# Handling of the final batch tile: a plain last step and epilogue in place of the split early/late Gram path, with its helpers and buffer shapes

A Trainium2 kernel in raw Bass, reviewed for correctness before it was run.

## The reference

~~~python
import numpy as np
import jax
import jax.numpy as jnp
def _softmax(x, axis=-1):
    return jax.nn.softmax(x, axis=axis)
def _gelu(x):
    return jax.nn.gelu(x, approximate=True)
def _silu(x):
    return jax.nn.silu(x)
def _sigmoid(x):
    return jax.nn.sigmoid(x)
def _layernorm(x, axis=-1, eps=1e-05):
    m = jnp.mean(x, axis=axis, keepdims=True)
    v = jnp.var(x, axis=axis, keepdims=True)
    return (x - m) / jnp.sqrt(v + eps)
def _scatter_add(tgt, idx, src, axis=0):
    return tgt.at[idx].add(src)
def _segment_sum(src, seg, n):
    return jax.ops.segment_sum(src, seg, n)
kernel_name = 'mk_dlrm_tower_d1_rec_r8_8c47dd'
def setup_inputs(seed: int=0):
    np.random.seed(seed)
    _w = jnp.asarray
    def _rec_inputs():
        import jax
        import jax.numpy as jnp
        _tk = jax.random.key(seed)
        dense_ctx = jax.random.normal(jax.random.fold_in(_tk, 190), (2048, 16), jnp.float32)
        ids = jnp.stack([jax.random.randint(jax.random.fold_in(_tk, 200 + f), (2048,), 0, v, jnp.int32) for f, v in enumerate([1000, 1000, 1250, 1250, 1000, 1000, 1000, 1000, 1000, 12500, 12500, 1250, 1250, 1250, 1250, 1000, 12500, 1250, 12500, 1000, 1000, 1250, 1000, 1250, 1000, 12500, 12500, 1000, 1250, 12500, 12500, 1000])], axis=1)
        tbl_0 = 0.05 * jax.random.normal(jax.random.fold_in(_tk, 500 + 0), (1000, 256), jnp.float32)
        tbl_1 = 0.05 * jax.random.normal(jax.random.fold_in(_tk, 500 + 1), (1000, 256), jnp.float32)
        tbl_2 = 0.05 * jax.random.normal(jax.random.fold_in(_tk, 500 + 2), (1250, 256), jnp.float32)
        tbl_3 = 0.05 * jax.random.normal(jax.random.fold_in(_tk, 500 + 3), (1250, 256), jnp.float32)
        tbl_4 = 0.05 * jax.random.normal(jax.random.fold_in(_tk, 500 + 4), (1000, 256), jnp.float32)
        tbl_5 = 0.05 * jax.random.normal(jax.random.fold_in(_tk, 500 + 5), (1000, 256), jnp.float32)
        tbl_6 = 0.05 * jax.random.normal(jax.random.fold_in(_tk, 500 + 6), (1000, 256), jnp.float32)
        tbl_7 = 0.05 * jax.random.normal(jax.random.fold_in(_tk, 500 + 7), (1000, 256), jnp.float32)
        tbl_8 = 0.05 * jax.random.normal(jax.random.fold_in(_tk, 500 + 8), (1000, 256), jnp.float32)
        tbl_9 = 0.05 * jax.random.normal(jax.random.fold_in(_tk, 500 + 9), (12500, 256), jnp.float32)
        tbl_10 = 0.05 * jax.random.normal(jax.random.fold_in(_tk, 500 + 10), (12500, 256), jnp.float32)
        tbl_11 = 0.05 * jax.random.normal(jax.random.fold_in(_tk, 500 + 11), (1250, 256), jnp.float32)
        tbl_12 = 0.05 * jax.random.normal(jax.random.fold_in(_tk, 500 + 12), (1250, 256), jnp.float32)
        tbl_13 = 0.05 * jax.random.normal(jax.random.fold_in(_tk, 500 + 13), (1250, 256), jnp.float32)
        tbl_14 = 0.05 * jax.random.normal(jax.random.fold_in(_tk, 500 + 14), (1250, 256), jnp.float32)
        tbl_15 = 0.05 * jax.random.normal(jax.random.fold_in(_tk, 500 + 15), (1000, 256), jnp.float32)
        tbl_16 = 0.05 * jax.random.normal(jax.random.fold_in(_tk, 500 + 16), (12500, 256), jnp.float32)
        tbl_17 = 0.05 * jax.random.normal(jax.random.fold_in(_tk, 500 + 17), (1250, 256), jnp.float32)
        tbl_18 = 0.05 * jax.random.normal(jax.random.fold_in(_tk, 500 + 18), (12500, 256), jnp.float32)
        tbl_19 = 0.05 * jax.random.normal(jax.random.fold_in(_tk, 500 + 19), (1000, 256), jnp.float32)
        tbl_20 = 0.05 * jax.random.normal(jax.random.fold_in(_tk, 500 + 20), (1000, 256), jnp.float32)
        tbl_21 = 0.05 * jax.random.normal(jax.random.fold_in(_tk, 500 + 21), (1250, 256), jnp.float32)
        tbl_22 = 0.05 * jax.random.normal(jax.random.fold_in(_tk, 500 + 22), (1000, 256), jnp.float32)
        tbl_23 = 0.05 * jax.random.normal(jax.random.fold_in(_tk, 500 + 23), (1250, 256), jnp.float32)
        tbl_24 = 0.05 * jax.random.normal(jax.random.fold_in(_tk, 500 + 24), (1000, 256), jnp.float32)
        tbl_25 = 0.05 * jax.random.normal(jax.random.fold_in(_tk, 500 + 25), (12500, 256), jnp.float32)
        tbl_26 = 0.05 * jax.random.normal(jax.random.fold_in(_tk, 500 + 26), (12500, 256), jnp.float32)
        tbl_27 = 0.05 * jax.random.normal(jax.random.fold_in(_tk, 500 + 27), (1000, 256), jnp.float32)
        tbl_28 = 0.05 * jax.random.normal(jax.random.fold_in(_tk, 500 + 28), (1250, 256), jnp.float32)
        tbl_29 = 0.05 * jax.random.normal(jax.random.fold_in(_tk, 500 + 29), (12500, 256), jnp.float32)
        tbl_30 = 0.05 * jax.random.normal(jax.random.fold_in(_tk, 500 + 30), (12500, 256), jnp.float32)
        tbl_31 = 0.05 * jax.random.normal(jax.random.fold_in(_tk, 500 + 31), (1000, 256), jnp.float32)
        _rk = jax.random.fold_in(_tk, 7)
        W_top1 = 0.0441942 * jax.random.normal(jax.random.fold_in(_tk, 801), (512, 512), jnp.float32)
        W_top2 = 0.0441942 * jax.random.normal(jax.random.fold_in(_tk, 802), (512, 256), jnp.float32)
        W_top3 = 0.0625 * jax.random.normal(jax.random.fold_in(_tk, 803), (256, 1), jnp.float32)
        b_top1 = jnp.zeros((512,), jnp.float32)
        b_top2 = jnp.zeros((256,), jnp.float32)
        return (dense_ctx, ids, tbl_0, tbl_1, tbl_2, tbl_3, tbl_4, tbl_5, tbl_6, tbl_7, tbl_8, tbl_9, tbl_10, tbl_11, tbl_12, tbl_13, tbl_14, tbl_15, tbl_16, tbl_17, tbl_18, tbl_19, tbl_20, tbl_21, tbl_22, tbl_23, tbl_24, tbl_25, tbl_26, tbl_27, tbl_28, tbl_29, tbl_30, tbl_31, W_top1, b_top1, W_top2, b_top2, W_top3)
    dense_ctx, ids, tbl_0, tbl_1, tbl_2, tbl_3, tbl_4, tbl_5, tbl_6, tbl_7, tbl_8, tbl_9, tbl_10, tbl_11, tbl_12, tbl_13, tbl_14, tbl_15, tbl_16, tbl_17, tbl_18, tbl_19, tbl_20, tbl_21, tbl_22, tbl_23, tbl_24, tbl_25, tbl_26, tbl_27, tbl_28, tbl_29, tbl_30, tbl_31, W_top1, b_top1, W_top2, b_top2, W_top3 = _rec_inputs()
    def _L0_rec_setup():
        import jax, jax.numpy as jnp
        import numpy as np
        B, N, D = (1024, 32, 256)
        key = jax.random.key(seed)
        x = jax.random.normal(key, (B, N, D), dtype=jnp.float32)
        return {'x': x}
    _L0_rec_all = _L0_rec_setup()
    _L0_rec_in = {k: v for k, v in _L0_rec_all.items() if k in ()}
    del _L0_rec_all
    return {'dense_ctx': dense_ctx, 'ids': ids, 'tbl_0': tbl_0, 'tbl_1': tbl_1, 'tbl_2': tbl_2, 'tbl_3': tbl_3, 'tbl_4': tbl_4, 'tbl_5': tbl_5, 'tbl_6': tbl_6, 'tbl_7': tbl_7, 'tbl_8': tbl_8, 'tbl_9': tbl_9, 'tbl_10': tbl_10, 'tbl_11': tbl_11, 'tbl_12': tbl_12, 'tbl_13': tbl_13, 'tbl_14': tbl_14, 'tbl_15': tbl_15, 'tbl_16': tbl_16, 'tbl_17': tbl_17, 'tbl_18': tbl_18, 'tbl_19': tbl_19, 'tbl_20': tbl_20, 'tbl_21': tbl_21, 'tbl_22': tbl_22, 'tbl_23': tbl_23, 'tbl_24': tbl_24, 'tbl_25': tbl_25, 'tbl_26': tbl_26, 'tbl_27': tbl_27, 'tbl_28': tbl_28, 'tbl_29': tbl_29, 'tbl_30': tbl_30, 'tbl_31': tbl_31, 'W_top1': W_top1, 'b_top1': b_top1, 'W_top2': W_top2, 'b_top2': b_top2, 'W_top3': W_top3}
def reference(dense_ctx, ids, tbl_0, tbl_1, tbl_2, tbl_3, tbl_4, tbl_5, tbl_6, tbl_7, tbl_8, tbl_9, tbl_10, tbl_11, tbl_12, tbl_13, tbl_14, tbl_15, tbl_16, tbl_17, tbl_18, tbl_19, tbl_20, tbl_21, tbl_22, tbl_23, tbl_24, tbl_25, tbl_26, tbl_27, tbl_28, tbl_29, tbl_30, tbl_31, W_top1, b_top1, W_top2, b_top2, W_top3):
    import jax
    import jax.numpy as jnp
    def _L0_rec_ref(x):
        import jax, jax.numpy as jnp
        import numpy as np
        B, N, D = (1024, 32, 256)
        b, n, d = x.shape
        iu, ju = jnp.triu_indices(n, k=1)
        dots = jnp.einsum('bnd,bmd->bnm', x, x)
        return dots[:, iu, ju]
    e = jnp.stack([tbl_0[ids[:, 0]], tbl_1[ids[:, 1]], tbl_2[ids[:, 2]], tbl_3[ids[:, 3]], tbl_4[ids[:, 4]], tbl_5[ids[:, 5]], tbl_6[ids[:, 6]], tbl_7[ids[:, 7]], tbl_8[ids[:, 8]], tbl_9[ids[:, 9]], tbl_10[ids[:, 10]], tbl_11[ids[:, 11]], tbl_12[ids[:, 12]], tbl_13[ids[:, 13]], tbl_14[ids[:, 14]], tbl_15[ids[:, 15]], tbl_16[ids[:, 16]], tbl_17[ids[:, 17]], tbl_18[ids[:, 18]], tbl_19[ids[:, 19]], tbl_20[ids[:, 20]], tbl_21[ids[:, 21]], tbl_22[ids[:, 22]], tbl_23[ids[:, 23]], tbl_24[ids[:, 24]], tbl_25[ids[:, 25]], tbl_26[ids[:, 26]], tbl_27[ids[:, 27]], tbl_28[ids[:, 28]], tbl_29[ids[:, 29]], tbl_30[ids[:, 30]], tbl_31[ids[:, 31]]], axis=1)
    z = _L0_rec_ref(e)
    z = z.reshape(z.shape[0], -1)
    h = jnp.concatenate([z, dense_ctx], axis=1)
    h = jnp.maximum(h @ W_top1 + b_top1, 0.0)
    h = jnp.maximum(h @ W_top2 + b_top2, 0.0)
    y = h @ W_top3
    return y
_drawn_inputs = setup_inputs
def setup_inputs(seed=0):
    import zlib
    import numpy as np
    out = dict(_drawn_inputs(seed))
    spreads = {'b_top1': (0.0, 0.1), 'b_top2': (0.0, 0.1)}
    factors = {}
    for name, (base, spread) in spreads.items():
        noise = np.random.default_rng([zlib.crc32(name.encode()), seed]).standard_normal(out[name].shape)
        drawn = base * np.exp(spread * noise) if base else spread * noise
        out[name] = jnp.asarray(drawn.astype(out[name].dtype))
    for name, factor in factors.items():
        out[name] = (out[name] * factor).astype(out[name].dtype)
    return out
~~~

## The kernel before

This version passed the check below.

~~~python
import concourse.bass as bass
from concourse import mybir
from contextlib import ExitStack
P = 128
D_HALVES = 2
QUAD = 4
CHUNK = 8
BUFFERS = 2
DMA = 16
SELECTED = (27, 31)
SELECT_CHUNKS = 8
def squares(fields):
    first, side = 0, fields // 2
    while side:
        yield first, side
        first += fields // 2 * side
        side //= 2
def rows_of_w1(fields, features):
    rows = []
    for _, side in squares(fields):
        for b in range(fields // 2 // side):
            for i in range(2 * b * side, (2 * b + 1) * side):
                for j in range((2 * b + 1) * side, (2 * b + 2) * side):
                    rows.append(i * (fields - 1) - i * (i - 1) // 2 + j - i - 1)
    return rows + list(range(len(rows), features))
def build(nc, dense_ctx, ids, ids_by_field, table_row_numbers, tables, w1, b1, w2, b2, w3, y):
    f32, i32, u32, f32r = mybir.dt.float32, mybir.dt.int32, mybir.dt.uint32, mybir.dt.float32r
    ALU, ACT = mybir.AluOpType, mybir.ActivationFunctionType
    batch, fields = ids.shape
    width = tables[0].shape[1]
    ctx_width = dense_ctx.shape[1]
    h1, h2 = w1.shape[1], w2.shape[1]
    pairs_of_fields = fields * (fields - 1) // 2
    features = pairs_of_fields + ctx_width
    tiles = batch // P
    chunks = fields // CHUNK
    quads = CHUNK // QUAD
    groups = P // QUAD
    firsts = fields - 1
    early = fields - CHUNK
    bank_groups = 4
    gram_fills = groups // bank_groups
    gram_fills_each = gram_fills // 2
    k1, m1, m2 = features // P, h1 // P, h2 // P
    assert width == D_HALVES * P and features == k1 * P and fields == groups == P // QUAD
    assert chunks == 4 and m1 == 4 and m2 == 2 and tiles % BUFFERS == 0
    pair_cols = BUFFERS * P
    select_rows = tables[SELECTED[0]].shape[0] // SELECT_CHUNKS
    assert all(tables[f].shape[0] == SELECT_CHUNKS * select_rows for f in SELECTED) and select_rows <= P
    def gathered(c, q):
        return [f for f in range(c * CHUNK + q * QUAD, c * CHUNK + (q + 1) * QUAD) if f not in SELECTED]
    TURN, LAYER1, LAYER2, LAYER3 = 1, 2, 3, 4
    FILLS = (LAYER3, LAYER2)
    with ExitStack() as ctx:
        def sbuf(name, shape, dt=f32):
            return ctx.enter_context(nc.sbuf_tensor(name, shape, dt))
        def psum(name, shape):
            return ctx.enter_context(nc.psum_tensor(name, shape, f32))
        def sem(name):
            return ctx.enter_context(nc.semaphore(name))
        ids_sb = sbuf("ids_sb", [P, BUFFERS, fields], i32)
        rows = [sbuf(f"rows{c}", [P, CHUNK, width]) for c in range(chunks)]
        emb_t = [sbuf(f"emb_t{u}", [P, D_HALVES, P, fields]) for u in range(BUFFERS)]
        dots = sbuf("dots", [P, fields, groups])
        dots_t = sbuf("dots_t", [P, (fields + 1) * fields])
        packed = sbuf("packed", [P, features])
        feat_t = sbuf("feat_t", [P, k1, P])
        hid1_t = sbuf("hid1_t", [P, m1, P])
        hid2_t = sbuf("hid2_t", [P, m2, P])
        y_sb = sbuf("y_sb", [P, BUFFERS])
        w1_sb = sbuf("w1_sb", [P, k1, h1])
        w2_sb = sbuf("w2_sb", [P, m1, h2])
        w3_sb = sbuf("w3_sb", [P, m2])
        b1_sb = sbuf("b1_sb", [P, m1])
        b2_sb = sbuf("b2_sb", [P, m2])
        ident = sbuf("ident", [P, P])
        n_sel = len(SELECTED)
        sel_raw = emb_t[1][0:select_rows].rearrange("p h s f -> p (h s f)")[
            :, 0:n_sel * SELECT_CHUNKS * width].rearrange("p (n c w) -> p n c w", n=n_sel, c=SELECT_CHUNKS)
        sel_high = sbuf("sel_high", [select_rows, n_sel, SELECT_CHUNKS, width], f32r)
        sel_low = sbuf("sel_low", [select_rows, n_sel, SELECT_CHUNKS, width], f32r)
        sel_ids = sbuf("sel_ids", [select_rows, n_sel, pair_cols], i32)
        onehot = sbuf("onehot", [select_rows, n_sel, SELECT_CHUNKS, pair_cols], f32r)
        row_numbers = sbuf("row_numbers", [select_rows, SELECT_CHUNKS])
        tr_ps = [[psum(f"tr_ps{h}{q}", [P, QUAD, P]) for q in range(quads)] for h in range(D_HALVES)]
        gram_ps = [psum(f"gram_ps{k}", [P, bank_groups * P]) for k in range(2)]
        def gram_out(k, columns, in_bank=bank_groups):
            return gram_ps[k][:, 0:in_bank * columns].rearrange("p (g n) -> p g n", g=in_bank)
        mlp_ps = gram_ps
        sel_ps = [psum(f"sel_ps{n}", [P, D_HALVES, pair_cols]) for n in range(n_sel)]
        ids_loaded = [sem(f"ids_loaded{u}") for u in range(BUFFERS)]
        rows_loaded = [[sem(f"rows_loaded{c}{q}") for q in range(quads)] for c in range(chunks)]
        tables_loaded = sem("tables_loaded")
        tables_high = sem("tables_high")
        tables_split = sem("tables_split")
        sel_ids_loaded = sem("sel_ids_loaded")
        onehot_built = sem("onehot_built")
        selected = sem("selected")
        selected_copied = sem("selected_copied")
        weights_loaded = sem("weights_loaded")
        ctx_loaded = sem("ctx_loaded")
        ident_filled = sem("ident_filled")
        ident_ready = sem("ident_ready")
        transposed = [sem(f"transposed{h}") for h in range(D_HALVES)]
        emb_copied = [sem(f"emb_copied{h}") for h in range(D_HALVES)]
        dots_spread = sem("dots_spread")
        packed_ready = [sem(f"packed_ready{k}") for k in range(2)]
        gram_done = [sem(f"gram_done{k}") for k in range(2)]
        dots_copied = [sem(f"dots_copied{k}") for k in range(2)]
        mlp_done = [sem(f"mlp_done{k}") for k in range(2)]
        mlp_copied = [sem(f"mlp_copied{k}") for k in range(2)]
        y_stored = sem("y_stored")
        pool_let_go = sem("pool_let_go")
        pe_let_go = sem("pe_let_go")
        def wait(eng, s, value):
            if not (isinstance(value, int) and value <= 0):
                eng.wait_ge(s, value)
        block = ctx.enter_context(nc.Block())
        @block.sync
        def _(sp):
            def load_ids(t, u):
                sp.dma_start(ids_sb[:, u, :], ids[bass.ds(t * P, P), :]).then_inc(ids_loaded[u], DMA)
            def reload_ids(t, u):
                sp.wait_ge(transposed[1], (t - BUFFERS + 1) * chunks * quads)
                load_ids(t, u)
            def load_ctx(t):
                if not isinstance(t, int) or t > 0:
                    sp.wait_ge(mlp_done[1], (t - 1) * FILLS[1] + TURN)
                sp.dma_start(packed[:, pairs_of_fields:], dense_ctx[bass.ds(t * P, P), :]).then_inc(ctx_loaded, DMA)
            def store_y(p):
                sp.wait_ge(mlp_copied[0], (p + 1) * BUFFERS * FILLS[0])
                with nc.allow_non_contiguous_dma(reason="the results, a word per sample"):
                    sp.dma_start(y[bass.ds(p * BUFFERS * P, BUFFERS * P), :].rearrange("(u p) o -> p (u o)", p=P),
                                 y_sb[:]).then_inc(y_stored, DMA)
            def load_sel_ids(p):
                wait(sp, onehot_built, p)
                for n, f in enumerate(SELECTED):
                    sp.dma_start(sel_ids[:, n, :], ids_by_field[f:f + 1, bass.ds(p * pair_cols, pair_cols)]
                                 .to_broadcast([select_rows, pair_cols])).then_inc(sel_ids_loaded, DMA)
            load_ids(0, 0)
            load_sel_ids(0)
            for n, f in enumerate(SELECTED):
                sp.dma_start(sel_raw[:, n], tables[f].rearrange("(c p) w -> p c w", p=select_rows)
                             ).then_inc(tables_loaded, DMA)
            sp.dma_start(row_numbers[:], table_row_numbers).then_inc(tables_loaded, DMA)
            load_ids(1, 1)
            sp.dma_start(w1_sb[:], w1.rearrange("(k p) n -> p k n", p=P)).then_inc(weights_loaded, DMA)
            sp.dma_start(w2_sb[:], w2.rearrange("(k p) n -> p k n", p=P)).then_inc(weights_loaded, DMA)
            with nc.allow_non_contiguous_dma(reason="columns of a few hundred words, once"):
                sp.dma_start(w3_sb[:], w3.rearrange("(k p) o -> p (k o)", p=P)).then_inc(weights_loaded, DMA)
                sp.dma_start(b1_sb[:], b1.rearrange("(k p) -> p k", p=P)).then_inc(weights_loaded, DMA)
                sp.dma_start(b2_sb[:], b2.rearrange("(k p) -> p k", p=P)).then_inc(weights_loaded, DMA)
            load_ctx(0)
            load_sel_ids(1)
            reload_ids(2, 0)
            load_ctx(1)
            with sp.Fori(1, tiles // BUFFERS - 1) as p:
                t = p * BUFFERS
                reload_ids(t + 1, 1)
                load_sel_ids(p + 1)
                load_ctx(t)
                store_y(p - 1)
                reload_ids(t + 2, 0)
                load_ctx(t + 1)
            reload_ids(tiles - 1, 1)
            load_ctx(tiles - 2)
            store_y(tiles // BUFFERS - 2)
            load_ctx(tiles - 1)
            store_y(tiles // BUFFERS - 1)
            sp.wait_ge(y_stored, DMA * (tiles // BUFFERS))
        @block.gpsimd
        def _(pool):
            def gather_chunk(p, u, c):
                t = p * BUFFERS + u
                if c == 0:
                    pool.wait_ge(ids_loaded[u], (p + 1) * DMA)
                wait(pool, transposed[1], ((t - 1) * chunks + c + 1) * quads
                     if not isinstance(t, int) or t > 0 else 0)
                pool.sem_inc(pool_let_go, 1)
                for q in range(quads):
                    for f in gathered(c, q):
                        pool.indirect_dma_start(
                            out=rows[c][:, f - c * CHUNK, :], out_offset=None, in_=tables[f],
                            in_offset=bass.IndirectOffsetOnAxis(ap=ids_sb[:, u, f:f + 1].bitcast(u32), axis=0),
                        ).then_inc(rows_loaded[c][q], DMA)
            gather_chunk(0, 0, 0)
            nc.gpsimd.memset(ident[:], 1.0).then_inc(ident_filled, 1)
            pool.wait_ge(ident_filled, 1)
            nc.gpsimd.affine_select(out=ident[:], in_=ident[:], compare_op=ALU.is_equal, fill=0.0, base=0,
                                    pattern=[[-1, P]], channel_multiplier=1).then_inc(ident_ready, 1)
            for c in range(1, chunks):
                gather_chunk(0, 0, c)
            for c in range(chunks):
                gather_chunk(0, 1, c)
            with pool.Fori(1, tiles // BUFFERS) as p:
                for u in range(BUFFERS):
                    for c in range(chunks):
                        gather_chunk(p, u, c)
        @block.tensor
        def _(pe):
            def transpose_quad(t, u, c, q):
                pe.wait_ge(rows_loaded[c][q], (t + 1) * len(gathered(c, q)) * DMA)
                for h in range(D_HALVES):
                    wait(pe, emb_copied[h], (t * chunks + c) * quads + q - quads + 1)
                    for f in gathered(c, q):
                        j = f - c * CHUNK
                        last = nc.tensor.transpose(tr_ps[h][q][:, j - q * QUAD, :], rows[c][:, j, h * P:(h + 1) * P],
                                                   ident[:])
                    last.then_inc(transposed[h], 1)
            def products(t, u, fill, moving, in_bank=bank_groups):
                columns = QUAD * (moving.stop - moving.start)
                for g in range(in_bank):
                    s = (fill * in_bank + g) * QUAD
                    for h in range(D_HALVES):
                        four = emb_t[u][:, h, s:s + QUAD, :]
                        last = nc.tensor.matmul(gram_out(fill % 2, columns, in_bank)[:, g, :],
                                                four.rearrange("p s f -> p (s f)"), four[:, :, moving],
                                                start=(h == 0), stop=(h == D_HALVES - 1))
                last.then_inc(gram_done[fill % 2], 1)
            def gram(t, u, part, moving=slice(0, firsts)):
                for fill in (2 * part, 2 * part + 1):
                    if fill == 0:
                        here = chunks if moving.stop == firsts else moving.stop // CHUNK
                        for h in range(D_HALVES):
                            pe.wait_ge(emb_copied[h], (t * chunks + here) * quads)
                        if u == 0:
                            pe.wait_ge(selected_copied, t // BUFFERS + 1)
                    if part == 0:
                        wait(pe, mlp_copied[fill % 2], t * FILLS[fill % 2])
                    else:
                        wait(pe, dots_copied[fill % 2], t * gram_fills_each + part)
                    products(t, u, fill, moving)
            def gram_late(t, u):
                for h in range(D_HALVES):
                    pe.wait_ge(emb_copied[h], (t + 1) * chunks * quads)
                for fill in range(2):
                    pe.wait_ge(dots_copied[fill], (t + 1) * gram_fills_each)
                    products(t, u, fill, slice(early, fields), groups // 2)
            def all_copied(t, fills):
                for k in range(2):
                    wait(pe, mlp_copied[k], t * FILLS[k] + min(fills, FILLS[k]))
            def turn(t):
                all_copied(t, 0)
                for k in range(2):
                    pe.wait_ge(packed_ready[k], t + 1)
                pe.wait_ge(ctx_loaded, (t + 1) * DMA)
                for i in range(k1):
                    k, j = i * 2 // k1, i % (k1 // 2)
                    last = nc.tensor.transpose(mlp_ps[k][:, j * P:(j + 1) * P], packed[:, i * P:(i + 1) * P], ident[:])
                    if j == k1 // 2 - 1:
                        last.then_inc(mlp_done[k], 1)
            def layer1(t):
                all_copied(t, TURN)
                for m in range(m1):
                    k = m * 2 // m1
                    at = (m % (m1 // 2)) * P
                    for i in range(k1):
                        last = nc.tensor.matmul(mlp_ps[k][:, at:at + P], w1_sb[:, i, m * P:(m + 1) * P],
                                                feat_t[:, i, :], start=(i == 0), stop=(i == k1 - 1))
                    if m % (m1 // 2) == m1 // 2 - 1:
                        last.then_inc(mlp_done[k], 1)
            def layer2(t):
                all_copied(t, LAYER1)
                for m in range(m2):
                    for i in range(m1):
                        last = nc.tensor.matmul(mlp_ps[m][:, 0:P], w2_sb[:, i, m * P:(m + 1) * P],
                                                hid1_t[:, i, :], start=(i == 0), stop=(i == m1 - 1))
                    last.then_inc(mlp_done[m], 1)
            def layer3(t):
                all_copied(t, LAYER2)
                for i in range(m2):
                    last = nc.tensor.matmul(mlp_ps[0][:, 0:1], hid2_t[:, i, :], w3_sb[:, i:i + 1],
                                            start=(i == 0), stop=(i == m2 - 1))
                last.then_inc(mlp_done[0], 1)
            def select(p, h, part):
                if h == 0 and part == 0:
                    pe.wait_ge(onehot_built, p + 1)
                    wait(pe, selected_copied, p)
                for n in range(n_sel):
                    for c in range(part * SELECT_CHUNKS // 4, (part + 1) * SELECT_CHUNKS // 4):
                        for table in (sel_high, sel_low):
                            last = nc.tensor.matmul(sel_ps[n][:, h, :], table[:, n, c, h * P:(h + 1) * P],
                                                    onehot[:, n, c, :], start=(c == 0 and table is sel_high),
                                                    stop=(c == SELECT_CHUNKS - 1 and table is sel_low))
                if h == D_HALVES - 1 and part == 3:
                    last.then_inc(selected, 1)
            def step(t, u, pair):
                o = 1 - u
                h = o
                gram(t - 1, o, 0)
                gram(t - 1, o, 1)
                transpose_quad(t, u, 0, 0)
                transpose_quad(t, u, 0, 1)
                gram(t - 1, o, 2)
                gram(t - 1, o, 3)
                transpose_quad(t, u, 1, 0)
                transpose_quad(t, u, 1, 1)
                select(pair, h, 0)
                select(pair, h, 1)
                turn(t - 1)
                if u == 0:
                    select(pair, h, 2)
                    select(pair, h, 3)
                    layer1(t - 1)
                    transpose_quad(t, u, 2, 0)
                else:
                    transpose_quad(t, u, 2, 0)
                    layer1(t - 1)
                    select(pair, h, 2)
                layer2(t - 1)
                transpose_quad(t, u, 2, 1)
                transpose_quad(t, u, 3, 0)
                layer3(t - 1)
                transpose_quad(t, u, 3, 1)
                if u == 1:
                    select(pair, h, 3)
            def last_step(t, u):
                o = 1 - u
                gram(t - 1, o, 0)
                gram(t - 1, o, 1)
                transpose_quad(t, u, 0, 0)
                transpose_quad(t, u, 0, 1)
                gram(t - 1, o, 2)
                gram(t - 1, o, 3)
                transpose_quad(t, u, 1, 0)
                transpose_quad(t, u, 1, 1)
                turn(t - 1)
                transpose_quad(t, u, 2, 0)
                layer1(t - 1)
                transpose_quad(t, u, 2, 1)
                layer2(t - 1)
                layer3(t - 1)
                for part in range(4):
                    gram(t, u, part, slice(0, early))
                transpose_quad(t, u, 3, 0)
                transpose_quad(t, u, 3, 1)
                gram_late(t, u)
                for stage in (turn, layer1, layer2, layer3):
                    stage(t)
            pe.wait_ge(ident_ready, 1)
            for c in range(chunks):
                for q in range(quads):
                    transpose_quad(0, 0, c, q)
                if c == 1:
                    pe.wait_ge(tables_split, 1)
                if c > 1:
                    for part in range(4):
                        select(0, c - 2, part)
            pe.wait_ge(weights_loaded, 5 * DMA)
            step(1, 1, 1)
            with pe.Fori(1, tiles // BUFFERS - 1) as p:
                step(p * BUFFERS, 0, p)
                step(p * BUFFERS + 1, 1, p + 1)
            step(tiles - 2, 0, tiles // BUFFERS - 1)
            last_step(tiles - 1, 1)
        def copies(eng, who, copy, bias_relu):
            def emb_copy(t, u, c, q):
                fs = gathered(c, q)
                j, n = fs[0] % QUAD, len(fs)
                eng.wait_ge(transposed[who], (t * chunks + c) * quads + q + 1)
                copy(emb_t[u][:, who, :, fs[0]:fs[0] + n].rearrange("p (g s) f -> p f s g", s=QUAD),
                     tr_ps[who][q][:, j:j + n, :].rearrange("p f (s g) -> p f s g", s=QUAD)
                     ).then_inc(emb_copied[who], 1)
            def dots_copy(t, part, moving=slice(0, firsts)):
                fill = 2 * part + who
                eng.wait_ge(gram_done[who], t * gram_fills_each + part + 1)
                blocks(moving, fill, bank_groups)
            def dots_copy_late(t):
                eng.wait_ge(gram_done[who], (t + 1) * gram_fills_each + 1)
                blocks(slice(early, fields), who, groups // 2)
            def blocks(moving, fill, in_bank):
                n = moving.stop - moving.start
                for s in range(QUAD):
                    own = slice(s * fields, (s + 1) * fields)
                    of_fill = dots[own, moving, fill * in_bank:(fill + 1) * in_bank]
                    last = copy(of_fill.rearrange("p f g -> p g f"),
                                gram_out(who, QUAD * n, in_bank)[own, :, s * n:(s + 1) * n])
                last.then_inc(dots_copied[who], 1)
            def stage_done(t, fills):
                eng.wait_ge(mlp_done[who], t * FILLS[who] + fills)
            def spread(t, late=0):
                if who == 0:
                    for k in range(2):
                        eng.wait_ge(dots_copied[k], (t + 1) * gram_fills_each + late)
                    n = firsts + late
                    nc.vector.transpose(dots_t[:, 0:n * fields], dots[:, 0:n, :].rearrange("p f g -> p (f g)")
                                        ).then_inc(dots_spread, 1)
            def pack_copy(t):
                eng.wait_ge(dots_spread, t + 1)
                for first, side in squares(fields):
                    if (side == fields // 2) == (who == 1):
                        count = fields // 2 // side
                        seen = dots_t[:].rearrange("p (b x) -> p b x", b=count)[:, :, 0:side * fields]
                        seen = seen.rearrange("p b (i j) -> p b i j", j=fields)[:, :, :, side:2 * side]
                        to = packed[:, first:first + count * side * side]
                        last = copy(to.rearrange("p (b i j) -> p b i j", b=count, j=side), seen)
                last.then_inc(packed_ready[who], 1)
            def pack_copy_late(t):
                eng.wait_ge(dots_spread, t + 1)
                by_fields = dots_t[:, 0:fields * fields].rearrange("p (i j) -> p i j", j=fields)
                for first, side in squares(fields):
                    if (side == fields // 2) == (who == 1):
                        count = fields // 2 // side
                        square = packed[:, first:first + count * side * side].rearrange(
                            "p (b i j) -> p b i j", b=count, j=side)
                        seen = dots_t[:].rearrange("p (b x) -> p b x", b=count)[:, :, 0:side * fields]
                        seen = seen.rearrange("p b (i j) -> p b i j", j=fields)[:, :, :, side:2 * side]
                        if side == fields // 2:
                            copy(square[:, 0, :, 0:early - side], seen[:, 0, :, 0:early - side])
                            last = copy(square[:, 0, :, early - side:],
                                        by_fields[:, early:, 0:side].rearrange("p j i -> p i j"))
                        elif side == CHUNK:
                            copy(square[:, 0], seen[:, 0])
                            last = copy(square[:, 1], by_fields[:, early:, early - side:early].rearrange("p j i -> p i j"))
                        else:
                            last = copy(square, seen)
                last.then_inc(packed_ready[who], 1)
            def turn_copy(t):
                stage_done(t, TURN)
                half = slice(who * k1 // 2, (who + 1) * k1 // 2)
                copy(feat_t[:, half, :], mlp_ps[who][:, 0:k1 // 2 * P].rearrange("p (k s) -> p k s", s=P)
                     ).then_inc(mlp_copied[who], 1)
            def layer1_copy(t):
                stage_done(t, LAYER1)
                for j in range(m1 // 2):
                    m = who * m1 // 2 + j
                    last = bias_relu(hid1_t[:, m, :], mlp_ps[who][:, j * P:(j + 1) * P], b1_sb[:, m:m + 1])
                last.then_inc(mlp_copied[who], 1)
            def layer2_copy(t):
                stage_done(t, LAYER2)
                bias_relu(hid2_t[:, who, :], mlp_ps[who][:, 0:P], b2_sb[:, who:who + 1]).then_inc(mlp_copied[who], 1)
            def layer3_copy(t, u):
                if who == 0:
                    stage_done(t, LAYER3)
                    if u == 0:
                        wait(eng, y_stored, t // BUFFERS * DMA)
                    copy(y_sb[:, u:u + 1], mlp_ps[0][:, 0:1]).then_inc(mlp_copied[0], 1)
            def selection(p):
                if who == 1:
                    eng.wait_ge(selected, p + 1)
                    for n, f in enumerate(SELECTED):
                        for u in range(BUFFERS):
                            last = copy(emb_t[u][:, :, :, f].rearrange("p h (g s) -> p h s g", s=QUAD),
                                        sel_ps[n][:, :, u * P:(u + 1) * P].rearrange("p h (s g) -> p h s g", s=QUAD))
                    last.then_inc(selected_copied, 1)
                elif not (isinstance(p, int) and p == tiles // BUFFERS - 1):
                    build_onehot(p + 1)
            def build_onehot(p):
                eng.wait_ge(sel_ids_loaded, (p + 1) * n_sel * DMA)
                wait(eng, selected, p)
                for n in range(n_sel):
                    for c in range(SELECT_CHUNKS):
                        last = nc.vector.tensor_scalar(onehot[:, n, c, :], sel_ids[:, n, :],
                                                       row_numbers[:, c:c + 1], None, ALU.is_equal)
                last.then_inc(onehot_built, 1)
            def step(t, u, pair):
                o = 1 - u
                dots_copy(t - 1, 0)
                dots_copy(t - 1, 1)
                emb_copy(t, u, 0, 0)
                emb_copy(t, u, 0, 1)
                dots_copy(t - 1, 2)
                dots_copy(t - 1, 3)
                spread(t - 1)
                if who == 0:
                    pack_copy(t - 1)
                emb_copy(t, u, 1, 0)
                if who == 1:
                    pack_copy(t - 1)
                emb_copy(t, u, 1, 1)
                turn_copy(t - 1)
                if u == 0:
                    selection(pair)
                if u == 0:
                    layer1_copy(t - 1)
                emb_copy(t, u, 2, 0)
                if u == 1:
                    layer1_copy(t - 1)
                layer2_copy(t - 1)
                emb_copy(t, u, 2, 1)
                emb_copy(t, u, 3, 0)
                layer3_copy(t - 1, o)
                emb_copy(t, u, 3, 1)
            def last_step(t, u):
                o = 1 - u
                dots_copy(t - 1, 0)
                dots_copy(t - 1, 1)
                emb_copy(t, u, 0, 0)
                emb_copy(t, u, 0, 1)
                dots_copy(t - 1, 2)
                dots_copy(t - 1, 3)
                spread(t - 1)
                if who == 0:
                    pack_copy(t - 1)
                emb_copy(t, u, 1, 0)
                if who == 1:
                    pack_copy(t - 1)
                emb_copy(t, u, 1, 1)
                turn_copy(t - 1)
                emb_copy(t, u, 2, 0)
                layer1_copy(t - 1)
                emb_copy(t, u, 2, 1)
                layer2_copy(t - 1)
                layer3_copy(t - 1, o)
                for part in range(4):
                    dots_copy(t, part, slice(0, early))
                emb_copy(t, u, 3, 0)
                emb_copy(t, u, 3, 1)
                dots_copy_late(t)
                spread(t, late=1)
                pack_copy_late(t)
                for stage in (turn_copy, layer1_copy, layer2_copy):
                    stage(t)
                layer3_copy(t, u)
            if who == 0:
                eng.wait_ge(tables_loaded, (n_sel + 1) * DMA)
                copy(sel_high[:], sel_raw).then_inc(tables_high, 1)
                eng.wait_ge(tables_high, 1)
                nc.vector.tensor_tensor(sel_low[:], sel_raw, sel_high[:].bitcast(f32), ALU.subtract
                                        ).then_inc(tables_split, 1)
                build_onehot(0)
            for c in range(chunks):
                for q in range(quads):
                    emb_copy(0, 0, c, q)
            if who == 1:
                eng.wait_ge(tables_split, 1)
            selection(0)
            eng.wait_ge(weights_loaded, 5 * DMA)
            step(1, 1, 1)
            with eng.Fori(1, tiles // BUFFERS - 1) as p:
                step(p * BUFFERS, 0, p)
                step(p * BUFFERS + 1, 1, p + 1)
            step(tiles - 2, 0, tiles // BUFFERS - 1)
            last_step(tiles - 1, 1)
        @block.vector
        def _(dve):
            copies(dve, 0, nc.vector.tensor_copy,
                   lambda out, x, bias: nc.vector.tensor_scalar(out, x, bias, 0.0, ALU.add, ALU.max))
        @block.scalar
        def _(act):
            copies(act, 1, nc.scalar.copy,
                   lambda out, x, bias: nc.scalar.activation(out, x, ACT.Relu, bias=bias))
def kernel(**inputs):
    import numpy as np
    import concourse.bacc as bacc
    from concourse.bass_utils import run_bass_kernel_spmd
    nc = bacc.Bacc("TRN2", target_bir_lowering=False, num_devices=1)
    arrays, aps = {}, {}
    for name, a in list(inputs.items()):
        a = np.ascontiguousarray(a)
        inputs[name] = a
    inputs["ids_by_field"] = np.ascontiguousarray(inputs["ids"].T)
    rows = inputs[f"tbl_{SELECTED[0]}"].shape[0] // SELECT_CHUNKS
    inputs["table_row_numbers"] = np.arange(rows * SELECT_CHUNKS, dtype=np.float32).reshape(SELECT_CHUNKS, rows).T.copy()
    inputs["W_top1"] = inputs["W_top1"][rows_of_w1(inputs["ids"].shape[1], inputs["W_top1"].shape[0])]
    for name, a in inputs.items():
        arrays[f"in_{name}"] = a
        aps[name] = nc.dram_tensor(f"in_{name}", a.shape, mybir.dt.from_np(a.dtype), kind="ExternalInput").ap()
    batch, fields = inputs["ids"].shape
    y = nc.dram_tensor("out_y", (batch, 1), mybir.dt.float32, kind="ExternalOutput").ap()
    build(nc, aps["dense_ctx"], aps["ids"], aps["ids_by_field"], aps["table_row_numbers"], [aps[f"tbl_{f}"] for f in range(fields)],
          aps["W_top1"], aps["b_top1"], aps["W_top2"], aps["b_top2"], aps["W_top3"], y)
    r = run_bass_kernel_spmd(nc, [arrays], core_ids=[0])
    return r.results[0]["out_y"]
~~~

## The change

The kernel gathers 32 embeddings per sample, forms pairwise dot products on TensorE, packs them and runs a three-layer MLP, pipelined one tile behind the gathers. This version drops the special path that computed the last tile's Gram matrix in two pieces. The last tile instead goes through the ordinary `step` with `pair` set to `None`, which skips the one-hot selection and places layers 2 and 3 later among the transposes. A plain epilogue of Gram, spread, pack and MLP follows, and `dots` shrinks to the 31 rows that are used.

~~~diff
--- before.py
+++ after.py
@@ -36,9 +36,8 @@
     chunks = fields // CHUNK
     quads = CHUNK // QUAD
     groups = P // QUAD
     firsts = fields - 1
-    early = fields - CHUNK
     bank_groups = 4
     gram_fills = groups // bank_groups
     gram_fills_each = gram_fills // 2
     k1, m1, m2 = features // P, h1 // P, h2 // P
@@ -60,9 +59,9 @@
             return ctx.enter_context(nc.semaphore(name))
         ids_sb = sbuf("ids_sb", [P, BUFFERS, fields], i32)
         rows = [sbuf(f"rows{c}", [P, CHUNK, width]) for c in range(chunks)]
         emb_t = [sbuf(f"emb_t{u}", [P, D_HALVES, P, fields]) for u in range(BUFFERS)]
-        dots = sbuf("dots", [P, fields, groups])
+        dots = sbuf("dots", [P, firsts, groups])
         dots_t = sbuf("dots_t", [P, (fields + 1) * fields])
         packed = sbuf("packed", [P, features])
         feat_t = sbuf("feat_t", [P, k1, P])
         hid1_t = sbuf("hid1_t", [P, m1, P])
@@ -83,10 +82,10 @@
         onehot = sbuf("onehot", [select_rows, n_sel, SELECT_CHUNKS, pair_cols], f32r)
         row_numbers = sbuf("row_numbers", [select_rows, SELECT_CHUNKS])
         tr_ps = [[psum(f"tr_ps{h}{q}", [P, QUAD, P]) for q in range(quads)] for h in range(D_HALVES)]
         gram_ps = [psum(f"gram_ps{k}", [P, bank_groups * P]) for k in range(2)]
-        def gram_out(k, columns, in_bank=bank_groups):
-            return gram_ps[k][:, 0:in_bank * columns].rearrange("p (g n) -> p g n", g=in_bank)
+        gram_out = [gram_ps[k][:, 0:bank_groups * QUAD * firsts].rearrange("p (g n) -> p g n", g=bank_groups)
+                    for k in range(2)]
         mlp_ps = gram_ps
         sel_ps = [psum(f"sel_ps{n}", [P, D_HALVES, pair_cols]) for n in range(n_sel)]
         ids_loaded = [sem(f"ids_loaded{u}") for u in range(BUFFERS)]
         rows_loaded = [[sem(f"rows_loaded{c}{q}") for q in range(quads)] for c in range(chunks)]
@@ -206,37 +205,27 @@
                         j = f - c * CHUNK
                         last = nc.tensor.transpose(tr_ps[h][q][:, j - q * QUAD, :], rows[c][:, j, h * P:(h + 1) * P],
                                                    ident[:])
                     last.then_inc(transposed[h], 1)
-            def products(t, u, fill, moving, in_bank=bank_groups):
-                columns = QUAD * (moving.stop - moving.start)
-                for g in range(in_bank):
-                    s = (fill * in_bank + g) * QUAD
-                    for h in range(D_HALVES):
-                        four = emb_t[u][:, h, s:s + QUAD, :]
-                        last = nc.tensor.matmul(gram_out(fill % 2, columns, in_bank)[:, g, :],
-                                                four.rearrange("p s f -> p (s f)"), four[:, :, moving],
-                                                start=(h == 0), stop=(h == D_HALVES - 1))
-                last.then_inc(gram_done[fill % 2], 1)
-            def gram(t, u, part, moving=slice(0, firsts)):
+            def gram(t, u, part):
                 for fill in (2 * part, 2 * part + 1):
                     if fill == 0:
-                        here = chunks if moving.stop == firsts else moving.stop // CHUNK
                         for h in range(D_HALVES):
-                            pe.wait_ge(emb_copied[h], (t * chunks + here) * quads)
+                            pe.wait_ge(emb_copied[h], (t + 1) * chunks * quads)
                         if u == 0:
                             pe.wait_ge(selected_copied, t // BUFFERS + 1)
                     if part == 0:
                         wait(pe, mlp_copied[fill % 2], t * FILLS[fill % 2])
                     else:
                         wait(pe, dots_copied[fill % 2], t * gram_fills_each + part)
-                    products(t, u, fill, moving)
-            def gram_late(t, u):
-                for h in range(D_HALVES):
-                    pe.wait_ge(emb_copied[h], (t + 1) * chunks * quads)
-                for fill in range(2):
-                    pe.wait_ge(dots_copied[fill], (t + 1) * gram_fills_each)
-                    products(t, u, fill, slice(early, fields), groups // 2)
+                    for g in range(bank_groups):
+                        s = (fill * bank_groups + g) * QUAD
+                        for h in range(D_HALVES):
+                            four = emb_t[u][:, h, s:s + QUAD, :]
+                            last = nc.tensor.matmul(gram_out[fill % 2][:, g, :], four.rearrange("p s f -> p (s f)"),
+                                                    four[:, :, 0:firsts],
+                                                    start=(h == 0), stop=(h == D_HALVES - 1))
+                    last.then_inc(gram_done[fill % 2], 1)
             def all_copied(t, fills):
                 for k in range(2):
                     wait(pe, mlp_copied[k], t * FILLS[k] + min(fills, FILLS[k]))
             def turn(t):
@@ -272,8 +261,10 @@
                     last = nc.tensor.matmul(mlp_ps[0][:, 0:1], hid2_t[:, i, :], w3_sb[:, i:i + 1],
                                             start=(i == 0), stop=(i == m2 - 1))
                 last.then_inc(mlp_done[0], 1)
             def select(p, h, part):
+                if p is None:
+                    return
                 if h == 0 and part == 0:
                     pe.wait_ge(onehot_built, p + 1)
                     wait(pe, selected_copied, p)
                 for n in range(n_sel):
@@ -306,38 +297,22 @@
                 else:
                     transpose_quad(t, u, 2, 0)
                     layer1(t - 1)
                     select(pair, h, 2)
-                layer2(t - 1)
-                transpose_quad(t, u, 2, 1)
-                transpose_quad(t, u, 3, 0)
-                layer3(t - 1)
-                transpose_quad(t, u, 3, 1)
+                if pair is None:
+                    transpose_quad(t, u, 2, 1)
+                    transpose_quad(t, u, 3, 0)
+                    layer2(t - 1)
+                    transpose_quad(t, u, 3, 1)
+                    layer3(t - 1)
+                else:
+                    layer2(t - 1)
+                    transpose_quad(t, u, 2, 1)
+                    transpose_quad(t, u, 3, 0)
+                    layer3(t - 1)
+                    transpose_quad(t, u, 3, 1)
                 if u == 1:
                     select(pair, h, 3)
-            def last_step(t, u):
-                o = 1 - u
-                gram(t - 1, o, 0)
-                gram(t - 1, o, 1)
-                transpose_quad(t, u, 0, 0)
-                transpose_quad(t, u, 0, 1)
-                gram(t - 1, o, 2)
-                gram(t - 1, o, 3)
-                transpose_quad(t, u, 1, 0)
-                transpose_quad(t, u, 1, 1)
-                turn(t - 1)
-                transpose_quad(t, u, 2, 0)
-                layer1(t - 1)
-                transpose_quad(t, u, 2, 1)
-                layer2(t - 1)
-                layer3(t - 1)
-                for part in range(4):
-                    gram(t, u, part, slice(0, early))
-                transpose_quad(t, u, 3, 0)
-                transpose_quad(t, u, 3, 1)
-                gram_late(t, u)
-                for stage in (turn, layer1, layer2, layer3):
-                    stage(t)
             pe.wait_ge(ident_ready, 1)
             for c in range(chunks):
                 for q in range(quads):
                     transpose_quad(0, 0, c, q)
@@ -351,40 +326,36 @@
             with pe.Fori(1, tiles // BUFFERS - 1) as p:
                 step(p * BUFFERS, 0, p)
                 step(p * BUFFERS + 1, 1, p + 1)
             step(tiles - 2, 0, tiles // BUFFERS - 1)
-            last_step(tiles - 1, 1)
+            step(tiles - 1, 1, None)
+            for c in range(chunks):
+                gram(tiles - 1, 1, c)
+            for stage in (turn, layer1, layer2, layer3):
+                stage(tiles - 1)
         def copies(eng, who, copy, bias_relu):
             def emb_copy(t, u, c, q):
                 fs = gathered(c, q)
                 j, n = fs[0] % QUAD, len(fs)
                 eng.wait_ge(transposed[who], (t * chunks + c) * quads + q + 1)
                 copy(emb_t[u][:, who, :, fs[0]:fs[0] + n].rearrange("p (g s) f -> p f s g", s=QUAD),
                      tr_ps[who][q][:, j:j + n, :].rearrange("p f (s g) -> p f s g", s=QUAD)
                      ).then_inc(emb_copied[who], 1)
-            def dots_copy(t, part, moving=slice(0, firsts)):
+            def dots_copy(t, part):
                 fill = 2 * part + who
                 eng.wait_ge(gram_done[who], t * gram_fills_each + part + 1)
-                blocks(moving, fill, bank_groups)
-            def dots_copy_late(t):
-                eng.wait_ge(gram_done[who], (t + 1) * gram_fills_each + 1)
-                blocks(slice(early, fields), who, groups // 2)
-            def blocks(moving, fill, in_bank):
-                n = moving.stop - moving.start
                 for s in range(QUAD):
                     own = slice(s * fields, (s + 1) * fields)
-                    of_fill = dots[own, moving, fill * in_bank:(fill + 1) * in_bank]
-                    last = copy(of_fill.rearrange("p f g -> p g f"),
-                                gram_out(who, QUAD * n, in_bank)[own, :, s * n:(s + 1) * n])
+                    of_fill = dots[own, :, fill * bank_groups:(fill + 1) * bank_groups]
+                    last = copy(of_fill.rearrange("p f g -> p g f"), gram_out[who][own, :, s * firsts:(s + 1) * firsts])
                 last.then_inc(dots_copied[who], 1)
             def stage_done(t, fills):
                 eng.wait_ge(mlp_done[who], t * FILLS[who] + fills)
-            def spread(t, late=0):
+            def spread(t):
                 if who == 0:
                     for k in range(2):
-                        eng.wait_ge(dots_copied[k], (t + 1) * gram_fills_each + late)
-                    n = firsts + late
-                    nc.vector.transpose(dots_t[:, 0:n * fields], dots[:, 0:n, :].rearrange("p f g -> p (f g)")
+                        eng.wait_ge(dots_copied[k], (t + 1) * gram_fills_each)
+                    nc.vector.transpose(dots_t[:, 0:firsts * fields], dots[:].rearrange("p f g -> p (f g)")
                                         ).then_inc(dots_spread, 1)
             def pack_copy(t):
                 eng.wait_ge(dots_spread, t + 1)
                 for first, side in squares(fields):
@@ -393,28 +364,8 @@
                         seen = dots_t[:].rearrange("p (b x) -> p b x", b=count)[:, :, 0:side * fields]
                         seen = seen.rearrange("p b (i j) -> p b i j", j=fields)[:, :, :, side:2 * side]
                         to = packed[:, first:first + count * side * side]
                         last = copy(to.rearrange("p (b i j) -> p b i j", b=count, j=side), seen)
-                last.then_inc(packed_ready[who], 1)
-            def pack_copy_late(t):
-                eng.wait_ge(dots_spread, t + 1)
-                by_fields = dots_t[:, 0:fields * fields].rearrange("p (i j) -> p i j", j=fields)
-                for first, side in squares(fields):
-                    if (side == fields // 2) == (who == 1):
-                        count = fields // 2 // side
-                        square = packed[:, first:first + count * side * side].rearrange(
-                            "p (b i j) -> p b i j", b=count, j=side)
-                        seen = dots_t[:].rearrange("p (b x) -> p b x", b=count)[:, :, 0:side * fields]
-                        seen = seen.rearrange("p b (i j) -> p b i j", j=fields)[:, :, :, side:2 * side]
-                        if side == fields // 2:
-                            copy(square[:, 0, :, 0:early - side], seen[:, 0, :, 0:early - side])
-                            last = copy(square[:, 0, :, early - side:],
-                                        by_fields[:, early:, 0:side].rearrange("p j i -> p i j"))
-                        elif side == CHUNK:
-                            copy(square[:, 0], seen[:, 0])
-                            last = copy(square[:, 1], by_fields[:, early:, early - side:early].rearrange("p j i -> p i j"))
-                        else:
-                            last = copy(square, seen)
                 last.then_inc(packed_ready[who], 1)
             def turn_copy(t):
                 stage_done(t, TURN)
                 half = slice(who * k1 // 2, (who + 1) * k1 // 2)
@@ -475,44 +426,20 @@
                     layer1_copy(t - 1)
                 emb_copy(t, u, 2, 0)
                 if u == 1:
                     layer1_copy(t - 1)
-                layer2_copy(t - 1)
-                emb_copy(t, u, 2, 1)
-                emb_copy(t, u, 3, 0)
-                layer3_copy(t - 1, o)
-                emb_copy(t, u, 3, 1)
-            def last_step(t, u):
-                o = 1 - u
-                dots_copy(t - 1, 0)
-                dots_copy(t - 1, 1)
-                emb_copy(t, u, 0, 0)
-                emb_copy(t, u, 0, 1)
-                dots_copy(t - 1, 2)
-                dots_copy(t - 1, 3)
-                spread(t - 1)
-                if who == 0:
-                    pack_copy(t - 1)
-                emb_copy(t, u, 1, 0)
-                if who == 1:
-                    pack_copy(t - 1)
-                emb_copy(t, u, 1, 1)
-                turn_copy(t - 1)
-                emb_copy(t, u, 2, 0)
-                layer1_copy(t - 1)
-                emb_copy(t, u, 2, 1)
-                layer2_copy(t - 1)
-                layer3_copy(t - 1, o)
-                for part in range(4):
-                    dots_copy(t, part, slice(0, early))
-                emb_copy(t, u, 3, 0)
-                emb_copy(t, u, 3, 1)
-                dots_copy_late(t)
-                spread(t, late=1)
-                pack_copy_late(t)
-                for stage in (turn_copy, layer1_copy, layer2_copy):
-                    stage(t)
-                layer3_copy(t, u)
+                if pair is None:
+                    emb_copy(t, u, 2, 1)
+                    emb_copy(t, u, 3, 0)
+                    layer2_copy(t - 1)
+                    emb_copy(t, u, 3, 1)
+                    layer3_copy(t - 1, o)
+                else:
+                    layer2_copy(t - 1)
+                    emb_copy(t, u, 2, 1)
+                    emb_copy(t, u, 3, 0)
+                    layer3_copy(t - 1, o)
+                    emb_copy(t, u, 3, 1)
             if who == 0:
                 eng.wait_ge(tables_loaded, (n_sel + 1) * DMA)
                 copy(sel_high[:], sel_raw).then_inc(tables_high, 1)
                 eng.wait_ge(tables_high, 1)
@@ -530,9 +457,14 @@
             with eng.Fori(1, tiles // BUFFERS - 1) as p:
                 step(p * BUFFERS, 0, p)
                 step(p * BUFFERS + 1, 1, p + 1)
             step(tiles - 2, 0, tiles // BUFFERS - 1)
-            last_step(tiles - 1, 1)
+            step(tiles - 1, 1, None)
+            for c in range(4):
+                dots_copy(tiles - 1, c)
+            for stage in (spread, pack_copy, turn_copy, layer1_copy, layer2_copy):
+                stage(tiles - 1)
+            layer3_copy(tiles - 1, 1)
         @block.vector
         def _(dve):
             copies(dve, 0, nc.vector.tensor_copy,
                    lambda out, x, bias: nc.vector.tensor_scalar(out, x, bias, 0.0, ALU.add, ALU.max))
~~~

## The check

The check is the build for the chip, then a run in the instruction-level simulator with its race detector on. The run must end, and the outputs must be finite and agree with the reference within bounds. The ways it can end:

A. it passes
B. a data race: two accesses to the same memory (SBUF, PSUM or DRAM) that nothing orders, a PSUM bank conflict among them
C. a semaphore race: a wait that different increments can meet, or an increment or clear that is not ordered with a wait and can change what the wait sees
D. deadlock or hang: instructions wait on each other for ever, whether the build finds the cycle, the simulator stops, or the run times out
E. NaN or inf turns up in an output or on the way
F. wrong values: finite, but they differ from the reference by more than the check allows
G. a read of memory that was never written or still holds another tile's data, or an access out of bounds
H. the build refuses the kernel: no space, an operand or instruction that the hardware rules do not allow, or a check of the builder such as low-precision accumulation
I. the chip stops the program with an error

## The review, before the run

The sizes are 16 tiles, 4 chunks of 2 quads, 8 Gram fills per tile (4 per bank), `FILLS = (4, 3)` and `firsts = 31`. Loop trips cover tiles 2 to 13. Tiles 1, 14 and 15 are straight-line steps.

**Order in `step(15, 1, None)`, the greatest deadlock risk.** After `turn(14)`, PE issues T(2,0), layer1, T(2,1), T(3,0), layer2, T(3,1), layer3. DVE and ACT issue emb(2,0), layer1_copy, emb(2,1), emb(3,0), layer2_copy, emb(3,1), layer3_copy.
- The transpose with index n waits for `emb_copied` ≥ n−1, so T(3,0) needs emb(2,0) and T(3,1) needs emb(2,1). Both copies precede anything that depends on a later PE instruction.
- layer2 waits for `mlp_copied` 58 and 44, which layer1_copy supplies. layer3 waits for 59 and 45, which layer2_copy supplies.
- Both sides branch on the same `pair is None`, so the orders agree and no cycle forms.

**Skipped selection.** `select` returns on `None`, so the waits on `onehot_built` and `selected_copied` are not made there. `selection` runs only when `u == 0`, so it never sees `None`. Pair 7 is finished in step 14. `gram(14, 0, 0)` waits for `selected_copied` ≥ 8, and that copy filled fields 27 and 31 of both `emb_t` buffers. The epilogue `gram(15, 1, 0)` is later on the same PE queue, so it needs no wait of its own.

**Epilogue counts.**
- `gram(15,1,0)` waits for `emb_copied` ≥ 128, which is 16 × 8. It also waits for `mlp_copied` ≥ 60 and 45, exactly the totals after tile 14.
- Parts 1 to 3 wait for `dots_copied` ≥ 61, 62 and 63. The copies wait for `gram_done` ≥ 61 to 64. Each fill has one copy.
- `spread(15)` waits for 64 on both `dots_copied` semaphores. `pack_copy` waits for `dots_spread` ≥ 16.
- `turn(15)` waits for `packed_ready` ≥ 16 and `ctx_loaded` ≥ 256. `packed_ready` also implies that both Gram banks have been read out before `turn` overwrites them.
- `mlp_copied[0]` ends at 64, the value `store_y(7)` waits for.

**SyncE against the new tail.** `store_y(6)` needs 56 and supplies `y_stored` 112, which `layer3_copy(14, 0)` requires. `load_ctx(15)` needs `mlp_done[1]` ≥ 43, reached by `turn(14)`. Neither depends on anything behind it.

**Buffer reuse.**
- `dots`: the writes for tile 15 follow `gram_done`, which follows `turn(14)`, `packed_ready` and `spread(14)`.
- `dots_t`: `spread(15)` waits for ACT's last dots copy, which follows ACT's `pack_copy(14)`.
- `packed`: tile 15's `pack_copy` writes follow tile 15's Gram, which is behind `turn(14)` on PE.
- `feat_t`, `hid1_t` and `hid2_t` are rewritten only after `mlp_done` of the next stage, behind their last PE readers.
- `emb_t[1]`: `gram(13,1)` is behind PE's tile-15 transposes, and nothing writes the buffer during `gram(15,1)`.

**Shapes.** `gram_out[k]` is [128, 4, 124], matching the 4 × 31 moving columns, and 496 words fit one 2 KiB bank. A dots block is [32, 4, 31] on both sides. The spread covers 31 × 32 = 992 columns on both sides. Packing reads rows up to 30: for side 1, block 15, the offset is 66·15+1 = 991, and for side 2 the largest is 959. No unwritten column of `dots_t` is touched.

**PSUM.** The allocation is still eight banks: four transpose, two Gram/MLP and two selection. Each accumulation group in a Gram bank closes before the next `start`, so the clearing of bits over a whole bank, which the Trainium skill's PSUM page describes, harms nothing.

**Leftovers.** No remaining code uses `early`, `gram_late`, `blocks` or `late`. The register expression `(t + 1) * chunks * quads` equals the old wait value. Precision and operand dtypes are unchanged.

The place that deserves the least trust is the reordered tail of `step` under `pair is None`, because three queues must agree there. Traced with numbers, they do.

A 95%, B 1%, C 0.5%, D 1.5%, E 0.3%, F 0.7%, G 0.4%, H 0.5%, I 0.1%.

Forecast: A.

## The result

The version passed the check.

## Why

The build and the simulator run with the race detector ended well, with outputs inside the bounds. The orders below are read from the code; no run isolates any one of them.

**The tail of `step(15, 1, None)`.** PE issues layer1, T(2,1), T(3,0), layer2, T(3,1), layer3. Each copier issues emb(2,0), layer1_copy, emb(2,1), emb(3,0), layer2_copy, emb(3,1), layer3_copy (the last is empty on ScalarE).
- T(3,0) of tile 15 is quad 126 counting from 0, so its `emb_copied` wait is for 125, which emb(2,0) reaches. T(3,1) waits for 126, which emb(2,1) reaches.
- layer2 waits for `mlp_copied` 58 and 44, layer3 for 59 and 45. These are 14·4+2, 14·3+2 and one more each.

Each of these waits is met by a copy that needs only PE instructions issued before the waiter. The two transpose buffers per half also leave slack. Suppose only one side had taken the new order. Either mixture still drains, because T(2,1) and T(3,0) do not need the copies that trade places with layer2_copy, and layer3 and T(3,1) need copies that both orders put ahead of layer3_copy and emb(3,1) (not run).

A slip that would hang: PE keeps layer3 before T(3,1), while the copiers move layer2_copy after emb(3,1). In code order, the waiter emb(3,1) stands ahead of layer2_copy in the copier's queue, and layer3 stands ahead of T(3,1) in PE's queue. emb(3,1) waits for T(3,1), and layer3 waits for layer2_copy (not run).

**Skipped selection.** `build_onehot` runs for pairs 0 to 7, so `onehot_built` ends at 8. Passing 8 instead of `None` would make `pe.wait_ge(onehot_built, p + 1)` wait for 9 for ever. Passing `None` without `if p is None:` would evaluate `None + 1`, since tile 15 enters with h = 0 and part 0 (neither run).

The pair-7 copy writes fields 27 and 31 of both `emb_t` buffers. `pe.wait_ge(selected_copied, t // BUFFERS + 1)`, made for tile 14, holds the later tile-15 Gram on the same queue as well.

**Bank reuse in the epilogue.** `gram(tiles - 1, 1, c)` waits for `mlp_copied` 60 and 45 at part 0, then for `dots_copied` 61 to 63. `turn` then waits for `packed_ready` 16, which follows `spread`, which follows `dots_copied` 64 on both banks. No bank is overwritten before it is read out.

**Reuse of `dots` and `dots_t`.**
- Tile 15's writes to `dots` wait for `gram_done`. That Gram is behind `turn(14)`, which waits for `packed_ready`, which follows the spread of tile 14.
- `spread(15)` waits for ACT's last dots copy, which is behind ACT's `pack_copy(14)`.

**Shapes.** `dots` has 31 × 32 = 992 columns, as many as `dots_t[:, 0:firsts * fields]`. The packing reads column 991 at most.

`dots_t` rightly keeps (fields + 1)·fields = 1056 columns. For side 1 its 16 blocks are then 66 apart, which is the diagonal step. Shrunk to 992 along with `dots`, the blocks would be 62 apart, and finite but wrong pairs would be packed (not run).

**Stores.** `layer3_copy(14, 0)` needs `y_stored` 112, the seventh store. `store_y(6)` needs `mlp_copied[0]` 56, complete with tile 13.

The earlier version's pass covers the order of the common loop but not this tail, whose order is new. The evidence does not settle whether either order is faster.

## On a chip

The Trainium skill's "PSUM — Partial Sum Buffer" says the hardware does not arbitrate bank collisions, and that an increment must sit on the producing engine instruction, or on a drain, to mark its completion; the code puts its matmul increments there. Nothing shown settles how the float32r high and low halves of the selected tables behave numerically on a chip, nor how long the new tail takes.

## The review in hindsight

The forecast was right. The deciding step was "layer2 waits for `mlp_copied` 58 and 44, which layer1_copy supplies", with layer3's 59 and 45, together with the transpose rule that index n needs `emb_copied` ≥ n−1. Those numbers, read against the queue orders, close the deadlock question for the reordered tail. The epilogue counts do the same for the epilogue's waits; buffer reuse and shapes rest on the review's separate checks.

Two statements are weaker than they look. "`emb_t[1]`: `gram(13,1)` is behind PE's tile-15 transposes" has the order reversed: that Gram is issued in `step(14, ...)`, ahead of those transposes. The reuse is safe for that reason, since `emb_copy` of tile 15 waits on `transposed`, and the pair-7 copy of fields 27 and 31 waits on `selected`, raised behind that Gram.

The review also rests the absence of a cycle partly on "so the orders agree" and calls the tail a place where "three queues must agree". Agreement is enough but not needed between these two orders, because each mixture of them also drains when traced. The wait values read against the queue orders are the proof, not the matching `if`.

## What to carry to other kernels

When a special last step is replaced by the common one, recount every semaphore at the tail with real totals, including waits that the skipped work would have made. For a reordered stage, write out each engine's queue and follow every wait to the instruction that meets it and to what stands ahead of that in its queue, checking that no chain returns to the waiter; matching order alone does not prove it. When a buffer shrinks, check each neighbour whose row pitch encodes an index, since it may have to keep its old size.
